# A change to a kernel

A Trainium2 kernel in Tile for eight cores. Each change is traced through the code before it is run; then its result is given, and at the end why.

## The inputs

From the reference program:

~~~python
kernel_name = 'mk_vit_tower_d1_tok_img512_r4_1a7c7f'
~~~

The reference program's inputs, by name, type and shape, before any split over the cores:

~~~text
x: bfloat16 [32, 1, 128, 128]
L0_tok_W1_w: bfloat16 [128, 256]
L0_tok_W1_b: bfloat16 [128]
L0_tok_W1_sw: bfloat16 [128, 256]
L0_tok_W1_sb: bfloat16 [128]
L0_tok_W2_w: bfloat16 [128, 256]
L0_tok_W2_b: bfloat16 [128]
L0_tok_W2_sw: bfloat16 [128, 256]
L0_tok_W2_sb: bfloat16 [128]
L0_tok_W3_w: bfloat16 [128, 128]
L0_tok_W3_b: bfloat16 [128]
L0_tok_eps_in1: bfloat16 [256]
L0_tok_eps_out1: bfloat16 [128]
L0_tok_eps_in2: bfloat16 [256]
L0_tok_eps_out2: bfloat16 [128]
L0_attn_kernel: bfloat16 [24, 128, 64]
L0_attn_head_kernel: bfloat16 [512, 128]
L0_ffn_ln_g: bfloat16 [128]
L0_ffn_ln_b: bfloat16 [128]
L0_ffn_w_r: bfloat16 [8, 128]
L0_ffn_b_r: bfloat16 [8]
L0_ffn_W1: bfloat16 [8, 128, 512]
L0_ffn_b1: bfloat16 [8, 512]
L0_ffn_W2: bfloat16 [8, 512, 128]
L0_ffn_b2: bfloat16 [8, 128]
~~~

## The kernel

This version passes the check below.

~~~python
import math
import numpy as np
import ml_dtypes
import concourse.bass as bass
import concourse.tile as tile
from concourse import mybir
from concourse.libnrt import PhysicalAddress, get_dma_mask_from_physical, logical_to_physical_core_id
ACT = mybir.ActivationFunctionType
ALU = mybir.AluOpType
BF = mybir.dt.bfloat16
F32 = mybir.dt.float32
AX = mybir.AxisListType
EPS = 1e-5
_AXES = ("core_a", "core_b", "hbm")
def input_shard_spec():
    return {"x": (_AXES, None, None, None)}
def _hadamard(n):
    h = np.ones((1, 1))
    while h.shape[0] < n:
        h = np.block([[h, h], [h, -h]])
    return h
def _split(a):
    hi = a.astype(ml_dtypes.bfloat16).astype(np.float64)
    lo = (a - hi).astype(ml_dtypes.bfloat16).astype(np.float64)
    return hi, lo
def _constants():
    H = _hadamard(128)
    hz = H / 16.0
    hz[:, 0] = 0.0
    h8 = H / 8.0
    eye = np.eye(128)
    pos = np.arange(64, dtype=np.float64)[:, None]
    div = np.exp(np.arange(0, 128, 2, dtype=np.float64) * (-math.log(10000.0) / 128))
    ang = pos * div
    pe = np.stack([np.sin(ang), np.cos(ang)], axis=-1).reshape(64, 128)
    pel = np.concatenate(_split(pe @ h8), axis=0)
    j0 = np.full((128, 128), 1.0 / 256.0)
    j0[0, :] = 0.0
    one = np.ones((128, 128))
    one[:, 0] = 0.0
    return [("eye", eye), ("h8", h8), ("hz", hz), ("j0", j0), ("pel", pel), ("one", one)]
def kernel(tc, ins, outs):
    nc = tc.nc
    out = outs[0]
    with (
        tc.tile_pool(name="sb", bufs=1) as sb,
        tc.tile_pool(name="ps", bufs=1, space=bass.MemoryType.PSUM) as pp,
    ):
        off = {}
        group = _constants()
        arr = np.concatenate([a for _, a in group], axis=1).astype(ml_dtypes.bfloat16)
        cst = sb.tile([128, arr.shape[1]], BF, name="cst")
        o = 0
        for n, a in group:
            off[n] = cst[:, o : o + a.shape[1]]
            o += a.shape[1]
        nc.gpsimd.dma_start(out=cst[:], in_=nc.inline_tensor(arr, name="kconst")[:])
        x_sb = sb.tile([128, 512], BF, name="x_sb")
        eps = sb.tile([128, 6], BF, name="eps")
        with nc.allow_non_contiguous_dma(reason="small columns"):
            xap = ins["x"][:, 0, :, :].rearrange("b (pr c iq il) w -> c iq (b pr) (il w)", pr=8, c=2, iq=4, il=2)
            for l in range(2):
                nc.sync.dma_start(out=eps[:, 4 + l : 5 + l], in_=ins[f"L0_tok_eps_out{l + 1}"][:].rearrange("(p o) -> p o", o=1))
            for l in range(2):
                nc.sync.dma_start(out=eps[:, 2 * l : 2 * l + 2], in_=ins[f"L0_tok_eps_in{l + 1}"][:].rearrange("(c p) -> p c", c=2))
            for c in range(2):
                nc.gpsimd.dma_start(out=x_sb[:, 256 * c : 256 * c + 256], in_=xap[c])
        recv = sb.tile([128, 7, 256], BF, name="recv")
        nc.vector.memset(recv[:].bitcast(mybir.dt.uint32), 0)
        with tc.collective(replica_groups=[list(range(8))], shared_outs=[recv[:]], sems=1) as cc:
            outt = _compute(tc, nc, sb, pp, ins, off, x_sb, eps)
            rows = out[:, :, :].rearrange("(r b) l d -> r (b l) d", r=8)
            nc.sync.dma_start(
                out=rows[0].rearrange("(p t) d -> p (t d)", t=2), in_=outt[:].rearrange("p t d -> p (t d)")
            )
            (recv_sem,) = cc.sems
            for arm in tc.SwitchCoreId([mybir.EngineType.Pool], n=512):
                rank = arm.logical % 8
                base = arm.logical - rank
                if rank == 0:
                    cc.wait_entry_barrier(synchronizes=[recv[:]])
                    total = 0
                    for r in range(1, 8):
                        p = logical_to_physical_core_id(base + r, arm.node_id_4, trn_type="TRN2")
                        total += bin(get_dma_mask_from_physical(p, arm.pa.phys)).count("1")
                    cc.wait_inc(recv_sem, total, acquire=[recv[:]])
                else:
                    ph = logical_to_physical_core_id(base, arm.node_id_4, trn_type="TRN2")
                    pa = PhysicalAddress.from_phys(ph, node_id=arm.node_id_4)
                    cc.remote_dma(
                        recv[:, rank - 1, :],
                        outt[:].rearrange("p t d -> p (t d)"),
                        remote_sem=recv_sem,
                        pid=pa.pnc,
                        routing_id=pa.rid,
                        dma_engine_mask=get_dma_mask_from_physical(arm.pa.phys, ph),
                    )
            nc.sync.dma_start(
                out=rows[1:8].rearrange("r (p t) d -> p r (t d)", t=2),
                in_=recv[:],
            )
def _compute(tc, nc, sb, pp, ins, C, x_sb, eps):
    with tc.manual_schedule():
        return _body(tc, nc, sb, pp, ins, C, x_sb, eps)
def _body(tc, nc, sb, pp, ins, off, x_sb, eps):
    def C(n):
        return off[n]
    sw = sb.tile([128, 2, 256], BF, name="sw")
    w = sb.tile([128, 2, 256], BF, name="w")
    bcol = sb.tile([128, 4], BF, name="bcol")
    lncol = sb.tile([128, 3], BF, name="lncol")
    w3 = sb.tile([128, 128], BF, name="w3")
    kern = sb.tile([128, 3, 8, 64], BF, name="kern")
    wo = sb.tile([128, 4, 128], BF, name="wo")
    w1 = sb.tile([128, 8, 512], BF, name="w1")
    w2 = sb.tile([128, 8, 4, 128], BF, name="w2")
    b1row = sb.tile([1, 4096], BF, name="b1row")
    b2 = sb.tile([128, 128], BF, name="b2")
    gtb = sb.tile([128, 2, 128], BF, name="gtb")
    wr = sb.tile([8, 128], BF, name="wr")
    br = sb.tile([1, 8], BF, name="br")
    warm = sb.tile([128, 512], BF, name="warm")
    ones = sb.tile([1, 256], BF, name="ones")
    sy, gp = nc.sync, nc.gpsimd
    def cvec(ap):
        return ap[:].rearrange("(p o) -> p o", o=1)
    def fl(t):
        return t.rearrange("p a b -> p (a b)")
    nc.vector.memset(warm[:].bitcast(mybir.dt.uint32), 0)
    nc.vector.memset(ones[:], 1.0)
    mxb = sb.tile([128, 2, 8], BF, name="mxb")
    neg = sb.tile([128, 128], BF, name="neg")
    nc.vector.memset(b2[:].bitcast(mybir.dt.uint32), 0)
    nc.vector.memset(fl(gtb[:]).bitcast(mybir.dt.uint32), 0)
    epsc = sb.tile([128, 2], F32, name="epsc")
    nc.vector.memset(epsc[:, 0:1], EPS)
    nc.vector.memset(epsc[:, 1:2], EPS * EPS)
    with nc.allow_non_contiguous_dma(reason="small columns"):
        sy.dma_start(out=w[:, 0, :], in_=ins["L0_tok_W1_w"][:, :])
        sy.dma_start(out=sw[:, 0, :], in_=ins["L0_tok_W1_sw"][:, :])
        sy.dma_start(out=w[:, 1, :], in_=ins["L0_tok_W2_w"][:, :])
        sy.dma_start(out=sw[:, 1, :], in_=ins["L0_tok_W2_sw"][:, :])
        gp.dma_start(out=bcol[:, 0:1], in_=cvec(ins["L0_tok_W1_b"]))
        gp.dma_start(out=bcol[:, 1:2], in_=cvec(ins["L0_tok_W2_b"]))
        gp.dma_start(out=bcol[:, 3:4], in_=cvec(ins["L0_tok_W2_sb"]))
        sy.dma_start(out=bcol[:, 2:3], in_=cvec(ins["L0_tok_W1_sb"]))
        sy.dma_start(out=w3[:], in_=ins["L0_tok_W3_w"][:, :])
        kd = ins["L0_attn_kernel"][:, :, :].rearrange("(h a) d k -> a d h k", a=3)
        sy.dma_start(out=kern[:, 0], in_=kd[0])
        sy.dma_start(out=lncol[:, 2:3], in_=cvec(ins["L0_tok_W3_b"]))
        sy.dma_start(out=kern[:, 1], in_=kd[1])
        sy.dma_start(out=wo[:], in_=ins["L0_attn_head_kernel"][:, :].rearrange("(c p) d -> p c d", p=128))
        sy.dma_start(out=kern[:, 2], in_=kd[2])
        sy.dma_start(out=lncol[:, 0:1], in_=cvec(ins["L0_ffn_ln_g"]))
        sy.dma_start(out=lncol[:, 1:2], in_=cvec(ins["L0_ffn_ln_b"]))
        sy.dma_start(out=wr[:], in_=ins["L0_ffn_w_r"][:, :])
        sy.dma_start(out=br[:], in_=ins["L0_ffn_b_r"][:].unsqueeze(0))
        w1d = ins["L0_ffn_W1"][:, :, :].rearrange("e d f -> d e f")
        sy.dma_start(out=b1row[:], in_=ins["L0_ffn_b1"][:, :].rearrange("e f -> (e f)").unsqueeze(0))
        sy.dma_start(out=w1[:, 0:4, :], in_=w1d[:, 0:4, :])
        sy.dma_start(out=w1[:, 4:8, :], in_=w1d[:, 4:8, :])
        w2d = ins["L0_ffn_W2"][:, :, :].rearrange("e (p c) d -> p e c d", c=4)
        sy.dma_start(out=w2[:, 0:4], in_=w2d[:, 0:4])
        sy.dma_start(out=w2[:, 4:8], in_=w2d[:, 4:8])
        gp.dma_start(out=b2[0:8, :], in_=ins["L0_ffn_b2"][:, :])
    ps = pp.tile([128, 8, 512], F32, name="ps")
    hacc = ps[:, 0, :]
    misc = ps[:, 1, :]
    h1 = hacc[:, 0:256]
    order = [2, 3, 4, 5, 6, 7]
    held = {}
    def bank(b=None):
        if b is None:
            b = order[0]
        order.remove(b)
        ap = ps[:, b, :]
        held[id(ap)] = (ap, b)
        return ap
    def done(ap):
        order.append(held.pop(id(ap))[1])
    def act_ev(out_ap, ap, in_ap=None):
        nc.scalar.copy(out_ap, ap if in_ap is None else in_ap)
        done(ap)
    def dve_ev(out_ap, ap, in_ap=None):
        nc.vector.tensor_copy(out_ap, ap if in_ap is None else in_ap)
        done(ap)
    def fill(n, t=None):
        for _ in range(n):
            nc.tensor.matmul(misc if t is None else t, lhsT=warm[:, 0:128], rhs=warm[:], start=True, stop=True)
    mm = nc.tensor.matmul
    xT = sb.tile([128, 2, 256], BF, name="xT")
    atS = sb.tile([128, 2, 4, 128], BF, name="atS")
    bS = sb.tile([128, 2, 4, 128], BF, name="bS")
    w1r = sb.tile([128, 8, 512], BF, name="w1r")
    wrr = sb.tile([128, 8], BF, name="wrr")
    nc.scalar.preload_act_table_set("sqrt_and_others")
    fill(5)
    eabs = sb.tile([128, 6], F32, name="eabs")
    ert = sb.tile([128, 6], F32, name="ert")
    esg = sb.tile([128, 6], F32, name="esg")
    fe = sb.tile([128, 6], F32, name="fe")
    def noise_a(a, b):
        e = eps[:, a:b]
        nc.vector.scalar_tensor_tensor(eabs[:, a:b], e, -1.0, e, op0=ALU.mult, op1=ALU.max)
        nc.scalar.activation(ert[:, a:b], eabs[:, a:b], ACT.Sqrt)
        nc.vector.tensor_scalar(esg[:, a:b], e, 0.0, 2.0, op0=ALU.is_ge, op1=ALU.mult)
    def noise_b(a, b):
        nc.vector.scalar_tensor_tensor(fe[:, a:b], esg[:, a:b], -1.0, ert[:, a:b], op0=ALU.add, op1=ALU.mult)
    xv = x_sb[:].rearrange("p (c il pc j) -> p c pc il j", c=2, il=2, pc=8, j=16)
    def patch(c):
        nc.vector.transpose(out=xT[:, c, :].rearrange("p (bp pc) -> p pc bp", pc=8), in_=xv[:, c])
    noise_a(4, 6)
    noise_b(4, 6)
    dg = sb.tile([128, 2, 128], BF, name="dg")
    for l in range(2):
        nc.vector.tensor_scalar(dg[:, l, :], C("eye"), fe[:, 4 + l : 5 + l], None, op0=ALU.mult)
    noise_a(0, 4)
    nc.scalar.preload_act_table_set("mish")
    patch(0)
    noise_b(0, 4)
    wn = sb.tile([128, 2, 2, 128], BF, name="wn")
    bn = sb.tile([128, 2], F32, name="bn")
    wT = sb.tile([128, 2, 2, 128], BF, name="wT")
    w3T = sb.tile([128, 128], BF, name="w3T")
    def noisy_pe(l):
        wb = bank()
        wtp = wb.bitcast(BF)
        swp = bank()
        for c in range(2):
            nc.tensor.transpose(wtp[:, c * 128 : (c + 1) * 128], w[:, l, c * 128 : (c + 1) * 128], C("eye"))
        for c in range(2):
            mm(swp[:, c * 128 : (c + 1) * 128], lhsT=sw[:, l, c * 128 : (c + 1) * 128], rhs=dg[:, l, :], start=True, stop=True)
        return wb, swp
    def noisy_dve(l, swp):
        for c in range(2):
            cs = slice(c * 128, c * 128 + 128)
            nc.vector.scalar_tensor_tensor(wn[:, l, c, :], swp[:, cs], fe[:, 2 * l + c : 2 * l + c + 1], wT[:, l, c, :], op0=ALU.mult, op1=ALU.add)
        done(swp)
    def noisy_b(l):
        nc.vector.scalar_tensor_tensor(bn[:, l : l + 1], bcol[:, 2 + l : 3 + l], fe[:, 4 + l : 5 + l], bcol[:, l : l + 1], op0=ALU.mult, op1=ALU.add)
    def tok_mm(l):
        g = bank()
        for c in range(2):
            mm(g[:, 0:256], lhsT=wn[:, l, c, :], rhs=xT[:, c, :], start=(c == 0), stop=(c == 1))
        return g
    wb0, swp0 = noisy_pe(0)
    wb1, swp1 = noisy_pe(1)
    dve_ev(fl(wT[:, 0]), wb0, wb0.bitcast(BF)[:, 0:256])
    patch(1)
    noisy_dve(0, swp0)
    dve_ev(fl(wT[:, 1]), wb1, wb1.bitcast(BF)[:, 0:256])
    noisy_b(0)
    noisy_dve(1, swp1)
    gi0 = tok_mm(0)
    mish = sb.tile([128, 256], F32, name="mish")
    nc.scalar.activation(mish[:], gi0[:, 0:256], ACT.Mish, bias=bn[:, 0:1])
    done(gi0)
    nc.scalar.preload_act_table_set("natural_log_exp_and_others")
    w3p = bank()
    mm(w3p[:, 0:128], lhsT=w3[:], rhs=C("h8"), start=True, stop=True)
    gi1 = tok_mm(1)
    for k in range(2):
        mm(h1, lhsT=C("pel"), rhs=C("eye")[:, 64 * k : 64 * k + 64].unsqueeze(1).broadcast_to((128, 4, 64)), start=(k == 0), stop=False, skip_group_check=True)
    dve_ev(w3T[:], w3p, w3p[:, 0:128])
    noisy_b(1)
    act = sb.tile([128, 256], BF, name="act")
    nc.vector.scalar_tensor_tensor(act[:], gi1[:, 0:256], bn[:, 1:2], mish[:], op0=ALU.add, op1=ALU.mult)
    done(gi1)
    nc.gpsimd.tensor_scalar(neg[:], C("eye"), -1.0, None, op0=ALU.mult)
    def qkv(a):
        pq = bank()
        for c in range(4):
            mm(pq[:, c * 128 : (c + 1) * 128], lhsT=kern[:, a, 2 * c : 2 * c + 2, :], rhs=C("hz"), start=True, stop=True)
        return pq, sb.tile([128, 4, 128], BF, name=f"qkvT{a}")
    def pair(L, Rr, par):
        pb_ = bank()
        for c in range(4):
            rs = slice(64 * par, 64 * par + 64)
            mm(pb_[:, c * 128 : (c + 1) * 128], lhsT=L[rs, c, :], rhs=Rr[rs, c, :], start=True, stop=True)
        return pb_
    pq, qT = qkv(0)
    nc.vector.tensor_scalar(fl(qT[:]), pq, 0.125, None, op0=ALU.mult)
    done(pq)
    mm(h1, lhsT=C("h8"), rhs=lncol[:, 2:3].broadcast_to((128, 256)), start=False, stop=False, skip_group_check=True)
    mm(h1, lhsT=w3T[:], rhs=act[:], start=False, stop=True, skip_group_check=True)
    sq1 = sb.tile([128, 256], BF, name="sq1")
    nc.scalar.activation(sq1[:], h1, ACT.Square)
    pk, kT = qkv(1)
    dve_ev(fl(kT[:]), pk)
    vp1 = bank()
    mm(vp1[:, 0:256], lhsT=C("j0"), rhs=sq1[:], start=True, stop=True)
    lnv = sb.tile([128, 256], F32, name="lnv")
    nc.scalar.activation(lnv[:], vp1[:, 0:256], ACT.Ln, bias=epsc[:, 0:1])
    done(vp1)
    rstd = sb.tile([128, 256], F32, name="rstd")
    nc.scalar.activation(rstd[:], lnv[:], ACT.Exp, scale=-0.5)
    pa0 = pair(kT, qT, 0)
    pa1 = pair(kT, qT, 1)
    wob = bank()
    woT_p = wob.bitcast(BF)
    for c in range(4):
        nc.tensor.transpose(woT_p[:, c * 128 : (c + 1) * 128], wo[:, c, :], C("eye"))
    woT = sb.tile([128, 512], BF, name="woT")
    act_ev(fl(atS[:, 1]), pa1)
    nc.vector.tensor_copy(fl(atS[:, 0, 0:2]), pa0[:, 0:256])
    xh = sb.tile([128, 256], BF, name="xh")
    nc.vector.tensor_tensor(xh[:], h1, rstd[:], op=ALU.mult)
    dve_ev(fl(atS[:, 0, 2:4]), pa0, pa0[:, 256:512])
    dve_ev(woT[:], wob, woT_p[:, 0:512])
    t1 = sb.tile([128, 128], BF, name="t1")
    gcol = sb.tile([128, 1], F32, name="gcol")
    nc.gpsimd.tensor_copy(gcol[:], lncol[:, 0:1])
    nc.gpsimd.tensor_scalar(t1[:, 1:128], C("hz")[:, 1:128], gcol[:], None, op0=ALU.mult)
    nc.gpsimd.tensor_copy(t1[:, 0:1], lncol[:, 1:2])
    pvv, vT = qkv(2)
    act_ev(fl(vT[:]), pvv)
    u = sb.tile([128, 8, 256], BF, name="u")
    for p in range(2):
        ts = slice(128 * p, 128 * p + 128)
        for g in range(2):
            pu = bank()
            for q in range(4):
                h = 4 * g + q
                mm(pu[:, q * 128 : (q + 1) * 128], lhsT=atS[:, h % 2, h // 2, :], rhs=xh[:, ts], start=True, stop=True)
            (dve_ev if g == 1 else act_ev)(u[:, 4 * g : 4 * g + 4, ts], pu, pu.rearrange("p (a b) -> p a b", a=4))
    S = []
    def scores(p):
        s = bank()
        S.append(s)
        for hf in range(2):
            im = 2 * p + hf
            mm(
                s[64 * hf : 64 * hf + 64, :], lhsT=xh[:, im * 64 : im * 64 + 64],
                rhs=u[:, :, im * 64 : im * 64 + 64].rearrange("d h t -> d t h"), start=True, stop=True,
            )
    woQ_p = bank()
    for c in range(4):
        mm(woQ_p[:, c * 128 : (c + 1) * 128], lhsT=woT[:, c * 128 : (c + 1) * 128], rhs=C("h8"), start=True, stop=True)
    woQ = sb.tile([128, 4, 128], BF, name="woQ")
    act_ev(fl(woQ[:]), woQ_p)
    scores(0)
    scores(1)
    mx, sm, pr, rs_, rc, pn, pt = ({} for _ in range(7))
    def bch(ap):
        return ap.unsqueeze(1).broadcast_to((128, 64, 8))
    def smax(p):
        with nc.allow_low_precision("the row maximum is rounded to bf16"):
            nc.vector.tensor_reduce(mxb[:, p, :], S[p].rearrange("p (t h) -> p h t", h=8), axis=AX.X, op=ALU.max)
    def ssub(p):
        mm(S[p], lhsT=neg[:], rhs=bch(mxb[:, p, :]), start=False, stop=True, skip_group_check=True)
    def sexp(p):
        pr[p] = sb.tile([128, 64, 8], BF, name=f"pr{p}")
        nc.scalar.activation(fl(pr[p][:]), S[p], ACT.Exp)
        done(S[p])
    def ssum(p):
        rs_[p] = sb.tile([128, 8], F32, name=f"rs{p}")
        nc.vector.tensor_reduce(rs_[p][:], pr[p][:].rearrange("p t h -> p h t"), axis=AX.X, op=ALU.add)
    def srec(p):
        rc[p] = sb.tile([128, 8], BF, name=f"rc{p}")
        with nc.allow_low_precision("softmax weights are rounded to bf16"):
            nc.vector.reciprocal(rc[p][:], rs_[p][:])
    def smul(p):
        pn[p] = sb.tile([128, 64, 8], BF, name=f"pn{p}")
        for g in range(2):
            hs_ = slice(4 * g, 4 * g + 4)
            nc.vector.tensor_tensor(pn[p][:, :, hs_], pr[p][:, :, hs_], rc[p][:, hs_].unsqueeze(1).broadcast_to((128, 64, 4)), op=ALU.mult)
    def strn(p):
        ptb = bank()
        pt_p = ptb.bitcast(BF)
        for h in range(8):
            r0 = 64 * (h % 2)
            nc.tensor.transpose(pt_p[r0 : r0 + 64, (h // 2) * 128 : (h // 2) * 128 + 128], pn[p][:, :, h], C("eye"))
        pt[p] = sb.tile([128, 4, 128], BF, name=f"pt{p}")
        return ptb
    def pt_ev(p, pt_p, ev):
        ev(fl(pt[p][:]), pt_p, pt_p.bitcast(BF)[:, 0:512])
    vS = sb.tile([128, 4, 4, 128], BF, name="vS")
    def values(im, ev):
        pv = bank()
        for par in range(2):
            mm(pv[64 * par : 64 * par + 64, :], lhsT=xh[:, im * 64 : im * 64 + 64], rhs=fl(bS[:, par]), start=True, stop=True)
        ev(fl(vS[:, im]), pv)
    def pv_mm(p):
        for hf in range(2):
            im = 2 * p + hf
            for c in range(4):
                mm(hacc[:, im * 64 : im * 64 + 64], lhsT=vS[:, im, c, :], rhs=pt[p][:, c, hf * 64 : hf * 64 + 64], start=False, stop=(c == 3), skip_group_check=True)
    def fold(e, b=None):
        pw = bank(b)
        mm(pw, lhsT=t1[:], rhs=w1[:, e, :], start=True, stop=True)
        return pw
    def fold_b(e):
        nc.gpsimd.tensor_tensor(w1r[0:1, e, :], w1r[0:1, e, :], b1row[0:1, e * 512 : (e + 1) * 512], op=ALU.add)
    def fold_ev(e, pw, ev):
        ev(w1r[:, e, :], pw)
        fold_b(e)
    smax(0)
    smax(1)
    pb0 = pair(vT, woQ, 0)
    pb1 = pair(vT, woQ, 1)
    act_ev(fl(bS[:, 0]), pb0)
    dve_ev(fl(bS[:, 1]), pb1)
    ssub(0)
    ssub(1)
    sexp(0)
    sexp(1)
    ssum(0)
    ssum(1)
    srec(0)
    srec(1)
    smul(0)
    smul(1)
    for im in range(4):
        values(im, act_ev)
    wrT = sb.tile([128, 8], BF, name="wrT")
    mm(misc[:, 448:456], lhsT=wr[:], rhs=C("eye")[0:8, 0:8], start=True, stop=True)
    f0 = fold(0)
    f1 = fold(1)
    f2 = fold(2)
    act_ev(w1r[:, 0, :], f0)
    q0 = strn(0)
    q1 = strn(1)
    f3 = fold(3, 3)
    f5 = fold(5)
    nc.vector.tensor_copy(wrT[:], misc[:, 448:456])
    pt_ev(0, q0, dve_ev)
    pt_ev(1, q1, dve_ev)
    act_ev(w1r[:, 1, :], f1)
    act_ev(w1r[:, 2, :], f2)
    fold_b(0)
    fold_b(1)
    pv_mm(0)
    pv_mm(1)
    mm(misc[:, 456:464], lhsT=t1[:], rhs=wrT[:], start=True, stop=True)
    f6 = fold(6, 6)
    rb = bank(2)
    mm(rb[:, 0:256], lhsT=C("eye")[0:1, :], rhs=ones[:], start=True, stop=False, skip_group_check=True)
    dve_ev(w1r[:, 3, :], f3)
    nc.vector.tensor_copy(wrr[:], misc[:, 456:464])
    nc.gpsimd.tensor_tensor(wrr[0:1, :], wrr[0:1, :], br[0:1, :], op=ALU.add)
    sq2 = sb.tile([128, 256], BF, name="sq2")
    nc.scalar.activation(sq2[:], h1, ACT.Square)
    for t in range(2):
        mm(misc[:, 480 + t : 481 + t], lhsT=sq2[:].rearrange("d (p t) -> d t p", t=2)[:, t], rhs=C("j0")[:, 1:2], start=True, stop=True)
    fill(3, ps[:, 5, :])
    lnr = sb.tile([128, 4], F32, name="lnr")
    nc.scalar.activation(lnr[:, 0:2], misc[:, 480:482], ACT.Ln, bias=epsc[:, 1:2], scale=1.0 + EPS)
    nc.scalar.activation(lnr[:, 2:4], misc[:, 480:482], ACT.Ln, bias=epsc[:, 0:1])
    rr = sb.tile([128, 4], F32, name="rr")
    nc.scalar.activation(rr[:], lnr[:], ACT.Exp, scale=-0.5)
    nc.scalar.preload_act_table_set("gelu_and_others")
    def perm(ap):
        return ap.rearrange("d (p t) -> d p t", t=2)
    h2f = sb.tile([128, 2, 128], F32, name="h2f")
    h2b = sb.tile([128, 2, 128], BF, name="h2b")
    n2 = sb.tile([128, 2, 128], BF, name="n2")
    nc.vector.tensor_copy(h2f[:].rearrange("d t p -> d p t"), perm(h1))
    nc.gpsimd.tensor_copy(h2b[:], h2f[:])
    nc.gpsimd.tensor_copy(fl(h2f[0:1, :, :]), ones[:])
    fold_b(2)
    dve_ev(w1r[:, 6, :], f6)
    fold_b(3)
    dr = sb.tile([128, 2, 128], BF, name="dr")
    for t in range(2):
        nc.vector.tensor_scalar(dr[:, t, :], C("eye"), rr[:, t : t + 1], None, op0=ALU.mult)
        mm(rb[:, t * 128 : t * 128 + 128], lhsT=C("one"), rhs=dr[:, t, :], start=False, stop=True, skip_group_check=True)
    mm(hacc, lhsT=t1[:], rhs=w1[:, 4, :], start=True, stop=True)
    held[id(hacc)] = (hacc, 0)
    fold_ev(5, f5, act_ev)
    nc.vector.tensor_tensor(fl(n2[:]), fl(h2f[:]), rb[:, 0:256], op=ALU.mult)
    done(rb)
    r1c = sb.tile([128, 2], F32, name="r1c")
    nc.vector.tensor_scalar(r1c[:], rr[:, 2:4], 0.5, 0.5, op0=ALU.mult, op1=ALU.add)
    hs = {}
    def mm1(e):
        b = 2 + 2 * (e % 2)
        hp = ps[:, b : b + 2, :].rearrange("p a (c t) -> p (a c) t", c=2)
        for c in range(4):
            mm(hp[:, c, :], lhsT=w1r[:, e, :].rearrange("p (f c) -> p c f", c=4)[:, c], rhs=fl(n2[:]), start=True, stop=True)
        h = sb.tile([128, 4, 2, 128], BF, name="hid", tag="hid", bufs=3)
        if e < 7:
            nc.scalar.activation(h[:].rearrange("p c t b -> p (c t b)"), fl(hp), ACT.Gelu)
        else:
            for t in range(2):
                nc.scalar.activation(h[:, :, t, :], hp.rearrange("p c (t b) -> p c t b", t=2)[:, :, t, :], ACT.Gelu)
        hs[e] = h
    for t in range(2):
        mm(misc[:, 448 + 8 * t : 456 + 8 * t], lhsT=n2[:, t, :], rhs=wrr[:], start=True, stop=True)
    mm1(0)
    lg = sb.tile([128, 2, 8], F32, name="lg")
    nc.vector.tensor_copy(fl(lg[:]), misc[:, 448:464])
    v8 = sb.tile([128, 2, 8], F32, name="v8")
    for t in range(2):
        nc.vector.max(v8[:, t, :], lg[:, t, :])
    df = sb.tile([128, 2], F32, name="df")
    nc.vector.tensor_tensor(df[:], v8[:, :, 0], v8[:, :, 1], op=ALU.subtract)
    th = sb.tile([128, 2], F32, name="th")
    nc.scalar.activation(th[:], df[:], ACT.Tanh, scale=0.5)
    f7 = fold(7, 7)
    mm1(1)
    for t in range(2):
        mm(misc[:, t * 160 : t * 160 + 128], lhsT=h2b[:, t, :], rhs=C("h8"), start=True, stop=True)
        mm(misc[:, t * 160 + 128 : t * 160 + 129], lhsT=h2b[:, t, :], rhs=C("eye")[:, 0:1], start=True, stop=True)
    ge0 = sb.tile([128, 2, 8], F32, name="ge0")
    ge1 = sb.tile([128, 2, 8], F32, name="ge1")
    def bc(ap):
        return ap.unsqueeze(2).broadcast_to((128, 2, 8))
    nc.vector.tensor_tensor(ge0[:], lg[:], bc(v8[:, :, 0]), op=ALU.is_ge)
    nc.vector.tensor_tensor(ge1[:], lg[:], bc(v8[:, :, 1]), op=ALU.is_ge)
    fold_ev(4, hacc, dve_ev)
    fold_b(6)
    mu = sb.tile([128, 2], F32, name="mu")
    acc = sb.tile([128, 2, 128], F32, name="acc")
    g1 = sb.tile([128, 2], F32, name="g1")
    gt = sb.tile([128, 2, 8], F32, name="gt")
    nc.vector.tensor_scalar(g1[:], th[:], -0.5, 0.5, op0=ALU.mult, op1=ALU.add)
    nc.vector.tensor_tensor(ge0[:], ge0[:], bc(th[:]), op=ALU.mult)
    nc.vector.tensor_tensor(ge0[:], ge0[:], bc(g1[:]), op=ALU.add)
    nc.vector.tensor_tensor(gt[:], ge0[:], ge1[:], op=ALU.mult)
    fold_ev(7, f7, dve_ev)
    for t in range(2):
        nc.vector.scalar_tensor_tensor(mu[:, t : t + 1], misc[:, t * 160 + 128 : t * 160 + 129], -1.0 / 16.0, rr[:, 2 + t : 3 + t], op0=ALU.mult, op1=ALU.mult)
    for t in range(2):
        nc.vector.tensor_scalar(acc[:, t, :], misc[:, t * 160 : t * 160 + 128], r1c[:, t : t + 1], mu[:, t : t + 1], op0=ALU.mult, op1=ALU.add)
    gT = sb.tile([128, 2, 128], BF, name="gT")
    gTp = misc[:, 256:384]
    outt = sb.tile([128, 2, 128], BF, name="outt")
    def mm2(e):
        yp = [ps[:, (0, 6, 7)[e % 3] if e < 7 or t == 0 else 2, t * 128 : t * 128 + 128] for t in range(2)]
        for t in range(2):
            for c in range(4):
                mm(yp[t], lhsT=hs[e][:, c, t, :], rhs=w2[:, e, c, :], start=(c == 0), stop=(c == 3))
        return yp
    def comb(e, yp):
        dst = outt if e == 7 else acc
        for t in range(2):
            nc.vector.scalar_tensor_tensor(dst[:, t, :], yp[t], gt[:, t, e : e + 1], acc[:, t, :], op0=ALU.mult, op1=ALU.add)
    for e in range(8):
        if e + 2 < 8:
            mm1(e + 2)
        yp = mm2(e)
        comb(e, yp)
        if e == 0:
            nc.vector.tensor_copy(gtb[:, :, 0:8], gt[:])
        if e == 2:
            for t in range(2):
                nc.tensor.transpose(gTp.bitcast(BF)[:, t * 128 : (t + 1) * 128], gtb[:, t, :], C("eye"))
            nc.vector.tensor_copy(fl(gT[:]), gTp.bitcast(BF))
        if e == 3:
            for t in range(2):
                mm(misc[:, t * 128 : (t + 1) * 128], lhsT=gT[:, t, :], rhs=b2[:], start=True, stop=True)
            nc.vector.tensor_tensor(fl(acc[:]), fl(acc[:]), misc[:, 0:256], op=ALU.add)
    return outt
~~~

## The check

Each version is built for the chip and then run in the instruction-level simulator with its race detector on. The run must end, and the outputs must be finite and agree with the reference within bounds. A version can fail by a data race, a semaphore race, a deadlock, NaN or inf, wrong values, a read of memory that it has not written, or a refusal by the build. The simulator fills memory that was never written with NaN and refuses most reads of bytes that still belong to an earlier tile. Tile gives a tile its slot at its first write; tiles of one tag take their slots in the order in which the code first writes them, while other ready work may be reordered; a deadlock over slots is found when the kernel is built.

## Change 1, to the kernel above

~~~diff
--- before.py
+++ after.py
@@ -65,8 +65,10 @@
                 nc.sync.dma_start(out=eps[:, 2 * l : 2 * l + 2], in_=ins[f"L0_tok_eps_in{l + 1}"][:].rearrange("(c p) -> p c", c=2))
             for c in range(2):
                 nc.gpsimd.dma_start(out=x_sb[:, 256 * c : 256 * c + 256], in_=xap[c])
-        recv = sb.tile([128, 7, 256], BF, name="recv")
-        nc.vector.memset(recv[:].bitcast(mybir.dt.uint32), 0)
+        recv = nc.dram_tensor("recvd", (7, 128, 256), BF)
+        zz = sb.tile([128, 7, 256], BF, name="zz")
+        nc.vector.memset(zz[:].bitcast(mybir.dt.uint32), 0)
+        nc.sync.dma_start(out=recv[:].rearrange("r p d -> p r d"), in_=zz[:])
         with tc.collective(replica_groups=[list(range(8))], shared_outs=[recv[:]], sems=1) as cc:
             outt = _compute(tc, nc, sb, pp, ins, off, x_sb, eps)
             rows = out[:, :, :].rearrange("(r b) l d -> r (b l) d", r=8)
@@ -88,7 +90,7 @@
                     ph = logical_to_physical_core_id(base, arm.node_id_4, trn_type="TRN2")
                     pa = PhysicalAddress.from_phys(ph, node_id=arm.node_id_4)
                     cc.remote_dma(
-                        recv[:, rank - 1, :],
+                        recv[rank - 1],
                         outt[:].rearrange("p t d -> p (t d)"),
                         remote_sem=recv_sem,
                         pid=pa.pnc,
@@ -96,7 +98,7 @@
                         dma_engine_mask=get_dma_mask_from_physical(arm.pa.phys, ph),
                     )
             nc.sync.dma_start(
-                out=rows[1:8].rearrange("r (p t) d -> p r (t d)", t=2),
+                out=rows[1:8].rearrange("r (p t) d -> r p (t d)", t=2),
                 in_=recv[:],
             )
 def _compute(tc, nc, sb, pp, ins, C, x_sb, eps):
~~~

### Trace

1. Hunk by hunk.
 - Hunk 1: `recv` stops being an SBUF tile `[128, 7, 256]` in pool `sb` and becomes `nc.dram_tensor("recvd", (7, 128, 256), BF)`. A new SBUF tile `zz` of the old shape is zeroed and copied into it on the sync queue. `shared_outs=[recv[:]]` now names DRAM.
 - Hunk 2: the destination of `cc.remote_dma` becomes `recv[rank - 1]`.
 - Hunk 3: the last store's output view becomes `r p (t d)`. No PSUM bank changes.

2. Space. `zz` takes 7 * 256 * 2 = 3584 bytes per partition, exactly what the old `recv` took in a `bufs=1` pool. SBUF does not grow. The DRAM tensor holds 7 * 128 * 256 * 2 = 458752 bytes, small for HBM.

3. Shapes of the zeroing copy. `recv[:].rearrange("r p d -> p r d")` gives (128, 7, 256), and `zz[:]` is (128, 7, 256). The innermost run is contiguous, 512 bytes. The SBUF side keeps its partitions in dim 0. The memset's bitcast of 1792 bf16 elements gives 896 uint32 words, a whole number.

4. Shapes of the remote write. Rank 1 writes `recv[0]`, rank 4 writes `recv[3]`, rank 7 writes `recv[6]`; each is (128, 256). The source `outt[:].rearrange("p t d -> p (t d)")` is (128, 256) as well. The seven slices are disjoint, and none lies outside the tensor.

5. Shapes of the last store. `rows[1:8]` is (7, 256, 128); with t=2 the view is (7, 128, 256), equal to `recv[:]`. Element (r, p, t*128+d) goes to row 2p+t of block r+1. The old form put the same elements in the same places with p and r exchanged. If it runs, the values are right. Both sides are now DRAM.

6. Can the zeros land after a peer's data? The zeroing DMA is issued before the collective is entered, and the collective names the same bytes in `shared_outs`. On rank 0, `cc.wait_entry_barrier(synchronizes=[recv[:]])` ties the barrier to them. For an SBUF tile the memset had the same duty. A DMA's landing is known by its semaphore, so the collective must wait for that DMA; the printed code leaves it to dependency tracking on `recv[:]`. The access is named there, so the edge can be drawn.

7. Does the final store wait for the data? `cc.wait_inc(recv_sem, total, acquire=[recv[:]])` covers the whole tensor on rank 0. The store on sync reads `recv[:]` after that acquire. `total` counts the bits of the engine masks, and the masks passed by ranks 1 to 7 come from the same pairs of cores. The sum still agrees after the change. On ranks 1 to 7 the store reads the local zeros, so no bytes unwritten are read.

8. How does rank 1 name rank 0's `recvd`? In `cc.remote_dma`, the target is given by a local access pattern plus `pid=pa.pnc` and `routing_id=pa.rid`. With SBUF this is enough: an SBUF tile has a fixed offset, the same on each core running this program, and the Trainium skill (DMA: Bandwidth & Descriptors) says entry 0 of the DGE table is the SBUF base. A DRAM tensor instead has a table entry from 1 upward, its address resolved per core. `recvd` is declared with no kind and nothing that makes it shared among cores, and two cores share one HBM stack, so their private copies must sit at different addresses. Nothing printed passes rank 0's address to rank 1.

9. Are remote writes to HBM impossible altogether? The skill's page on hangs counts a remote DMA into HBM as a kind of remote write, so the chip can do it. The question is narrower: whether this call accepts an ordinary internal DRAM tensor as `shared_outs` and remote destination. The pair `pid`, `routing_id` selects a core, which fits an SBUF window and not a private DRAM allocation. The bodies of `tc.collective` and `remote_dma` are not printed, so acceptance cannot be closed by a line.

10. Weighing. Shapes, space, counts and the values of the store hold. The riskiest access is `recv[rank - 1]` as a remote target in DRAM, an operand without a peer address. The first expected failure is a refusal at build, at the collective's shared outputs or the remote copy. Should the builder accept it and resolve the peer's tensor, steps 5 to 7 predict right results; an unordered zeroing copy would be the next risk. The forecast is a refusal by the build.

Verdict before the run: the build refuses it (chance of passing: 27 in 100).

### Result

The version passed the check.

## Why change 1 passed

A near version produced NaN or inf:

~~~text
concourse.bass_interp.WorkerFailure: Worker process crashed during simulation: 3 (exit code 1), 6 (exit code 1), 7 (exit code 1)
Worker 3 raised bass_rust.NonfiniteError: recvd has 229376 nan elements, 100%
(The other workers' errors are in this exception's `raised`, and on stderr.)
~~~

From that version to this one:

~~~diff
--- before.py
+++ after.py
@@ -67,4 +67,7 @@
                 nc.gpsimd.dma_start(out=x_sb[:, 256 * c : 256 * c + 256], in_=xap[c])
         recv = nc.dram_tensor("recvd", (7, 128, 256), BF)
+        zz = sb.tile([128, 7, 256], BF, name="zz")
+        nc.vector.memset(zz[:].bitcast(mybir.dt.uint32), 0)
+        nc.sync.dma_start(out=recv[:].rearrange("r p d -> p r d"), in_=zz[:])
         with tc.collective(replica_groups=[list(range(8))], shared_outs=[recv[:]], sems=1) as cc:
             outt = _compute(tc, nc, sb, pp, ins, off, x_sb, eps)
~~~

The change most easily breaks at the last store. On every core it reads all of `recv[:]`, yet only the arm `if rank == 0:` receives peers' data; ranks 1 to 7 read their own copy of `recvd`. What keeps that read clean is the pair `nc.vector.memset(zz[:].bitcast(mybir.dt.uint32), 0)` and `nc.sync.dma_start(out=recv[:].rearrange("r p d -> p r d"), in_=zz[:])`.

The near version lacks those lines. Its message says `recvd has 229376 nan elements, 100%` on worker 3, and 7 * 128 * 256 = 229376, the whole tensor. Workers 3, 6 and 7 crashed, and only worker 3's error is printed. The reader is not named; the only printed local read of `recvd` is the final store. The rule comes from the check's text: memory never written is filled with NaN.

On rank 0, `cc.wait_entry_barrier(synchronizes=[recv[:]])` names the zeroed bytes; how the peers' writes are held back is not printed. `cc.wait_inc(recv_sem, total, acquire=[recv[:]])` holds the later read of `recv[:]` until the count arrives, although by itself it holds no engine. The seven slices `recv[rank - 1]` are disjoint and fill the tensor. The passing run shows that the builder accepts a DRAM tensor as shared output and remote destination.

On a chip. No chip run of this version is shown, and a pass in the simulator leaves that open.

The trace in hindsight. Step 8 went wrong in what it concludes. It says the private copies "must sit at different addresses" and that "Nothing printed passes rank 0's address to rank 1", and step 10 turns that into a refusal. The addressing of `cc.remote_dma` was assumed, although step 9 itself cites the skill's remark that a remote DMA into HBM is a kind of remote write and leaves acceptance open. Step 9 is false where it says that the pair `pid`, `routing_id` "fits an SBUF window and not a private DRAM allocation": the version passed with such an allocation as the destination. The printed code already names the peer, through `pid=pa.pnc` and `routing_id=pa.rid`, and declares the buffer in `shared_outs=[recv[:]]`; no line or page forbids DRAM there. A doubt without a rule was ranked above the traced evidence.

Step 7 did reach the real risk: ranks 1 to 7 read "the local zeros, so no bytes unwritten are read". Step 6 rightly asked for an ordering of the zeroing DMA. Step 10 named that order as its second risk; the passing run reported no such race. The byte counts in step 2 and the shapes in steps 3 to 5 recount correctly.

To carry over. When a receive buffer moves from SBUF to DRAM, check that its initial fill moves with it for every core that reads it without receiving, and do not forecast a refusal of a remote DRAM destination without a rule that states it.
